# A change to a kernel

A Trainium2 kernel in Tile. Each change is traced through the code before it is run; then its result is given, and at the end why.

## The inputs

From the reference program:

~~~python
kernel_name = 'mk_macaron_d2_jaxref_r8_f4e529'
~~~

The reference program's inputs, by name, type and shape:

~~~text
L0_attn_x: float32 [8, 256, 128]
L0_attn_W_dq: float32 [128, 32]
L0_attn_W_uq: float32 [32, 128]
L0_attn_W_dkv: float32 [128, 32]
L0_attn_W_uk: float32 [32, 128]
L0_attn_W_uv: float32 [32, 128]
L0_attn_W_o: float32 [128, 128]
L0_ffn_norm_weight: float32 [128]
L0_ffn_router_weight: float32 [8, 128]
L0_ffn_gate_up_weight: float32 [8, 704, 128]
L0_ffn_down_weight: float32 [8, 128, 352]
L0_ffn_residual_alpha: float32 []
L1_attn_gate_W: float32 [1152, 128]
L1_attn_value_W: float32 [128, 128]
L1_attn_gamma: float32 [128]
L1_attn_beta: float32 [128]
L1_ffn_W_r: float32 [128, 128]
L1_ffn_W_k: float32 [128, 128]
L1_ffn_W_v: float32 [128, 128]
L1_ffn_mu_r: float32 [128]
L1_ffn_mu_k: float32 [128]
~~~

## The kernel

This version passes the check below. Parts that the changes do not touch are left out, as marked.

~~~python
from contextlib import ExitStack
import concourse.bass as bass
import concourse.tile as tile
from concourse import mybir
from concourse.masks import make_identity
from concourse._compat import with_exitstack
F32 = mybir.dt.float32
BF16 = mybir.dt.bfloat16
F16 = mybir.dt.float16
I32 = mybir.dt.int32
U32 = mybir.dt.uint32
AF = mybir.ActivationFunctionType
ALU = mybir.AluOpType
AX = mybir.AxisListType
PSUM = bass.MemoryType.PSUM
DRAM = bass.MemoryType.DRAM
P = 128
NG = 4
GT = 4
S = 256
E = 8
HID = 352
NT = NG * GT
NH2 = 2
HT = NT // NH2
NS = 23
HC = (0, 128, 224)
ROUND = float(3 * 2**22)
NH = 16
DK = 8
DC = 32
SHIFTS = (0, -32, -16, -4, -1, 1, 4, 16, 32)
PAD = 32
# ... lines 34 to 42 stand in the diff
    ps = ctx.enter_context(tc.tile_pool(name="ps", bufs=8, space=PSUM))
    def ctile(name, shape, dtype=F32):
        return const.tile(shape, dtype, tag=name, name=name)
# ... lines 46 to 100 stand in the diff
    nc.gpsimd.memset(before, 1.0)
    nc.gpsimd.affine_select(
        out=before, in_=before, compare_op=ALU.is_gt, fill=0.0, base=0,
        pattern=[[1, P]], channel_multiplier=-1,
# ... lines 105 to 107 left out
    same_e = ctile("same_e", [P, E], BF16)
# ... lines 109 to 116 left out
        pattern=[[E, HT], [0, E]], channel_multiplier=-1,
    )
    iota_r = ctile("iota_r", [P, P], F16)
    nc.gpsimd.iota(
        iota_r, pattern=[[1, P]], base=0, channel_multiplier=0, allow_small_or_imprecise_dtypes=True
    )
    iota_t = ctile("iota_t", [P, NS])
    nc.gpsimd.iota(
        iota_t, pattern=[[1, NS]], base=0, channel_multiplier=0, allow_small_or_imprecise_dtypes=True
    )
    iota_e = ctile("iota_e", [P, E])
    nc.gpsimd.iota(
        iota_e, pattern=[[1, E]], base=0, channel_multiplier=0, allow_small_or_imprecise_dtypes=True
    )
    tok1 = ctile("tok1", [P, HT])
    nc.gpsimd.iota(
        tok1, pattern=[[P, HT]], base=1, channel_multiplier=1, allow_small_or_imprecise_dtypes=True
    )
    minus_half = ctile("minus_half", [P, 2 * HT])
    nc.gpsimd.memset(minus_half, -0.5)
    euler = ctile("euler", [P, HT])
# ... lines 138 to 158 stand in the diff
        st = wk.tile([P, GT, 6], F32, tag="st", name="st", bufs=3)
        mv = wk.tile([P, GT, 2], F32, tag="mv", name="mv", bufs=3)
        for t in range(GT):
            nc.vector.bn_stats(st[:, t, :], src[:, t, :])
        for t in range(GT):
            nc.vector.bn_aggr(mv[:, t, :], st[:, t, :])
        n = 2 if moe else 1
        vv = wk.tile([P, n, GT], F32, tag=f"vv{n}", name="vv", bufs=3)
# ... lines 167 to 171 left out
        rs = wk.tile([P, n, GT], F32, tag=f"rs{n}", name="rs", bufs=3)
# ... lines 173 to 176 left out
    def normalise(dst, src, mv, rs, k=0):
# ... lines 178 to 182 left out
    def transposed(src, n=GT):
        pt = bank([P, GT, P], "pt")
        for t in range(n):
            nc.tensor.transpose(pt[:, t, :], src[:, t, :], ident)
        return pt
    def layer_norm_T(g):
        mv, rs = stats(x[g])
        y = wk.tile([P, GT, P], F32, tag="y", name="y")
        normalise(y, x[g], mv, rs)
        return transposed(y)
    def moe_layer(n):
        r = {
            "rows": [
                dram.tile([HT * P, P], F32, name=f"rows{n}{h}", tag=f"rows{n}{h}")
                for h in range(NH2)
            ],
# ... lines 199 to 271 stand in the diff
        hs = slice(HT * h, HT * h + HT)
        top, which = r["top"][:, hs, :], r["which"][:, hs, :]
        wf = wk.tile([P, 2, HT, 1], F32, tag="wf", name="wf")
        nc.vector.tensor_copy(wf, which[:, :, 0:2].rearrange("p t c -> p c t").unsqueeze(3))
        shape = [P, 2, HT, E]
        oh = wk.tile(shape, F32, tag="oh", name="oh")
        nc.vector.tensor_tensor(
            oh, wf.to_broadcast(shape), iota_e.unsqueeze(1).unsqueeze(1).to_broadcast(shape),
            ALU.is_equal,
        )
        m = wk.tile([P, HT * E], BF16, tag="m", name="m")
# ... lines 283 to 292 stand in the diff
        nc.tensor.matmul(flat, lhsT=before, rhs=m, start=True, stop=False)
# ... lines 294 to 309 stand in the diff
        nc.vector.tensor_scalar(nt, nt, ROUND, ROUND, ALU.add, ALU.subtract)
        end = wk.tile([P, E], F32, tag="end", name="end")
        nc.vector.tensor_tensor_scan(end, one8, nt, 0.0, ALU.mult, ALU.add)
        base = wk.tile([P, E], F32, tag="base", name="base")
        nc.vector.tensor_tensor(base, end, nt, ALU.subtract)
        nc.vector.tensor_scalar(base, base, float(P), None, ALU.mult)
        slot = wk.tile([P, HT, E], F32, tag="slot", name="slot")
# ... lines 317 to 329 left out
        row = wk.tile([P, 2 * HT], F32, tag="row", name="row")
# ... lines 331 to 334 left out
        nc.vector.tensor_tensor(
            hit, iota_t.unsqueeze(1).to_broadcast(wide), tl.unsqueeze(2).to_broadcast(wide),
            ALU.is_equal,
        )
        val = wk.tile(wide, F16, tag="val", name="val", bufs=1)
        for c in range(2):
            cs = slice(HT * c, HT * c + HT)
            nc.vector.tensor_tensor(
# ... lines 343 to 358 stand in the diff
            end[0:1, 0 : E - 1].unsqueeze(1).to_broadcast([1, NS, E - 1]), ALU.is_ge,
        )
# ... lines 361 to 383 stand in the diff
                i = i0 + j
                nc.gpsimd.indirect_dma_start(
# ... lines 386 to 483 stand in the diff
            if gc < 4:
# ... lines 485 to 499 stand in the diff
    BLOCKS = ((0, 0), (1, 0), (1, 1))
# ... lines 501 to 514 stand in the diff
            kT = now["wk"].tile([P, 4, GT * P], F32, tag="kT", name="kT")
            for b in range(2):
                seq[2 * g + b].update(cT=cT, qT=qT, kT=kT, va=va[g % 2], t=2 * b)
        def heads_in(g, h2):
            cT, qT, kT = (seq[2 * g][n] for n in ("cT", "qT", "kT"))
# ... lines 520 to 543 left out
        def batch(units):
            work = []
            for kind, n in units:
                i, k = divmod(n, 6)
                for j in (2 * (k % 2), 2 * (k % 2) + 1):
                    work.append((kind, i, k // 2, j, bank([P, 4, P], "sc")))
            for kind, i, block, j, sc in work:
                q, k = BLOCKS[block]
                if q == k:
                    mask = mask_q if kind == "max" else mask_k
                    nc.tensor.matmul(sc, lhsT=ident_b, rhs=mask, start=True, stop=False)
            for hg in range(4):
                for kind, i, block, j, sc in work:
                    q, k = BLOCKS[block]
                    r = slice(32 * j, 32 * j + 32)
                    qs = seq[i]["qT"][r, hg, bass.ts(seq[i]["t"] + q, P)]
                    ks = seq[i]["kT"][r, hg, bass.ts(seq[i]["t"] + k, P)]
                    lhsT, rhs = (qs, ks) if kind == "max" else (ks, qs)
                    nc.tensor.matmul(
                        sc[:, hg, :], lhsT=lhsT, rhs=rhs, start=(q != k),
                        stop=(q != k or hg == 3),
                    )
            for kind, i, block, j, sc in work:
                if kind == "max":
                    if block == 0:
                        dst = mpad[i % 2][0][:, :, j, DK]
                    else:
                        if "tmp" not in seq[i]:
                            seq[i]["tmp"] = wk.tile([P, 2, 4, 4], F32, tag="mtmp", name="mtmp")
                        dst = seq[i]["tmp"][:, block - 1, j, :]
                    nc.vector.tensor_reduce(out=dst, in_=sc, axis=AX.X, op=ALU.max, negate=True)
                else:
                    if block not in seq[i]:
# ... lines 577 to 588 stand in the diff
            dst = seq[i]["qT"][:, :, bass.ts(seq[i]["t"] + q, P)]
            nc.vector.tensor_tensor(dst, dst, pm, ALU.add)
        def values(i, q):
            po = bank([P, 4, P], "po")
            for hg in range(4):
                for k in range(q + 1):
                    for j in range(4):
                        nc.tensor.matmul(
                            po[32 * j : 32 * j + 32, hg, :],
                            lhsT=seq[i]["va"][:, seq[i]["t"] + k, 4 * hg + j, :],
                            rhs=seq[i][q + k][:, j, hg, :], start=(k == 0), stop=(k == q),
                        )
# ... lines 601 to 610 stand in the diff
                seq[i]["o"][:, q, :].rearrange("p (h j d) -> p h j d", h=4, d=DK),
                pa[:, :, :, 0:DK], ri.to_broadcast([P, 4, 4, DK]), ALU.mult,
            )
        def turn_out(i):
            pt = transposed(seq[i]["o"], 2)
            oT = wk.tile([P, 2, P], F32, tag="oT", name="oT")
            nc.scalar.copy(oT, pt[:, 0:2, :])
            seq[i]["oT"] = oT
        def add_out(i):
            pr = bank([P, 2, P], "pr")
            for q in range(2):
                nc.tensor.matmul(
                    pr[:, q, :], lhsT=seq[i]["oT"][:, q, :], rhs=wo, start=True, stop=True
                )
            dst = x[i // 2][:, seq[i]["t"] : seq[i]["t"] + 2, :]
            nc.vector.tensor_tensor(dst, dst, pr, ALU.add)
        follow = {}
# ... lines 628 to 683 stand in the diff
        nc.gpsimd.memset(yT[:, :, 0:1], 0.0)
        nc.scalar.copy(yT[:, :, 1 : S + 1], pt.rearrange("p (b t) d -> p b (t d)", b=2))
        cur, prev = yT[:, :, 1 : S + 1], yT[:, :, 0:S]
        df = now["wk"].tile([P, 2, S], F32, tag="w5", name="df")
        nc.gpsimd.tensor_tensor(df, cur, prev, ALU.subtract)
        xk = wk.tile([P, 2, S], F32, tag="xk", name="xk")
        nc.vector.scalar_tensor_tensor(xk, df, mu_k, prev, ALU.mult, ALU.add)
        xr = now["wk"].tile([P, 2, S], F32, tag="xr", name="xr")
# ... lines 692 to 700 left out
        rk = now["wk"].tile([P, GT * P], F32, tag="w1", name="rk", bufs=3)
        nc.scalar.activation(rk, pk, AF.Relu)
        ka = now["wk"].tile([P, GT * P], F32, tag="w2", name="ka")
        nc.gpsimd.tensor_tensor(ka, rk, rk, ALU.mult)
        r = now["wk"].tile([P, GT, P], F32, tag="w4", name="r")
# ... lines 706 to 709 left out
        rv = now["wk"].tile([P, GT, P], F32, tag="w3", name="rv")
# ... lines 711 to 716 left out
        pt = layer_norm_T(g)
        yT = wk.tile([P, GT * P], F32, tag="nT", name="yT", bufs=3)
        nc.scalar.copy(yT, pt.rearrange("p t d -> p (t d)"))
        return yT
    def shift_body(g, yT):
# ... lines 722 to 725 left out
        vT = now["wk"].tile([P, 2, S + 2 * PAD], F32, tag="w6", name="vT")
# ... lines 727 to 730 left out
        for n, s in enumerate(SHIFTS):
# ... lines 732 to 736 left out
            gs = now["wk"].tile([P, 2, S], F32, tag="w1", name="gs", bufs=3)
# ... lines 738 to 741 left out
            if on not in acc:
                acc[on] = now["wk"].tile([P, 2, S], F32, tag="w4" if on == "vector" else "w5", name=f"acc_{on}")
                eng.tensor_tensor(acc[on], gs, shifted, ALU.mult)
            else:
                pd = now["wk"].tile([P, 2, S], F32, tag="w2" if on == "vector" else "w3", name=f"pd_{on}")
# ... lines 747 to 749 left out
        po = bank([P, GT, P], "po")
        flat = acc["vector"].rearrange("p b s -> p (b s)")
        for t in range(GT):
            nc.tensor.transpose(po[:, t, :], flat[:, bass.ts(t, P)], ident)
        mv, rs = stats(po)
        z = wk.tile([P, GT, P], F32, tag="y", name="z")
        normalise(z, po, mv, rs)
        shape = [P, GT, P]
# ... lines 758 to 800 stand in the diff
            if 2 < i + 1 < len(todo):
                if i + 1 == NG - 1:
# ... lines 803 to 811 stand in the diff
    import numpy as np
    import concourse.bacc as bacc
# ... lines 814 to 841 stand in the diff
    for name, v in host.items():
        v = np.ascontiguousarray(v)
        arrays[f"in_{name}"] = v
        args[name] = nc.dram_tensor(
            f"in_{name}", v.shape, mybir.dt.from_np(v.dtype), kind="ExternalInput"
        ).ap()
    out = nc.dram_tensor("out_0", (NG * GT * P, P), F32, kind="ExternalOutput").ap()
# ... lines 849 to 852 left out
~~~

## The check

Each version is built for the chip and then run in the instruction-level simulator with its race detector on. The run must end, and the outputs must be finite and agree with the reference within bounds. A version can fail by a data race, a semaphore race, a deadlock, NaN or inf, wrong values, a read of memory that it has not written, or a refusal by the build. The simulator fills memory that was never written with NaN and refuses most reads of bytes that still belong to an earlier tile. Tile gives a tile its slot at its first write; tiles of one tag take their slots in the order in which the code first writes them, while other ready work may be reordered; a deadlock over slots is found when the kernel is built.

## Change 1, to the kernel above

~~~diff
--- before.py
+++ after.py
@@ -34,9 +34,33 @@
 NEG = -1e30
 LN_EPS = 1e-5
 RMS_EPS = 1e-6
+class InOrder:
+    def __init__(self, tc, engine):
+        self.tc, self.engine, self.last, self.on = tc, engine, None, True
+    def __getattr__(self, name):
+        do = getattr(self.engine, name)
+        def issue(*args, **kw):
+            ins = do(*args, **kw)
+            if self.on:
+                self.tc.keep_in_program_order(ins)
+            self.last = ins
+            return ins
+        return issue
+    def value_load(self, *args, **kw):
+        with self.tc.issue_after(self.last.ins):
+            return self.engine.value_load(*args, **kw)
+class Engines:
+    def __init__(self, tc):
+        self.nc = tc.nc
+        self.all = []
+        for name in ("tensor", "vector", "scalar", "gpsimd", "sync"):
+            setattr(self, name, InOrder(tc, getattr(tc.nc, name)))
+            self.all.append(getattr(self, name))
+    def __getattr__(self, name):
+        return getattr(self.nc, name)
 @with_exitstack
 def tile_macaron(ctx: ExitStack, tc: tile.TileContext, a: dict, out: bass.AP):
-    nc = tc.nc
+    nc = Engines(tc)
     const = ctx.enter_context(tc.tile_pool(name="const", bufs=1))
     wk = ctx.enter_context(tc.tile_pool(name="wk", bufs=2))
     dram = ctx.enter_context(tc.tile_pool(name="dram", bufs=1, space=DRAM))
@@ -46,55 +70,40 @@
     x = [ctile(f"x{g}", [P, GT, P]) for g in range(NG)]
     xv = a["x"].rearrange("(g t p) d -> g p t d", p=P, t=GT)
     nc.sync.dma_start(out=x[0], in_=xv[0])
-    norm_w = ctile("norm_w", [P, 1])
-    nc.scalar.dma_start(out=norm_w, in_=a["norm_w"])
-    router = ctile("router", [P, E])
-    nc.scalar.dma_start(out=router, in_=a["routerT"])
-    ha = ctile("ha", [P, 1])
-    nc.scalar.dma_start(out=ha, in_=a["alpha"].partition_broadcast(P))
+    few = ctile("few", [P, E + 4])
+    nc.scalar.dma_start(out=few, in_=a["few"])
+    router, norm_w, ha = few[:, 0:E], few[:, E : E + 1], few[:, E + 1 : E + 2]
+    mu_r, mu_k = few[:, E + 2 : E + 3], few[:, E + 3 : E + 4]
+    nc.sync.dma_start(out=x[1], in_=xv[1])
     gu = ctile("gu", [P, E, 2 * HID])
     dw = ctile("dw", [P, E, len(HC), P])
     nc.vector.memset(dw[0:32, :, 2, :], 0.0)
-    for g in range(1, NG):
+    half = E // 2
+    nc.sync.dma_start(out=gu[:, 0:half, :], in_=a["guT"][:, 0:half, :])
+    nc.sync.dma_start(out=dw[:, :, 0:2, :], in_=a["dwT"][:, :, 0:2, :])
+    nc.sync.dma_start(out=dw[32:P, :, 2, :], in_=a["dwT"][32:P, :, 2, :])
+    nc.sync.dma_start(out=gu[:, half:E, :], in_=a["guT"][:, half:E, :])
+    for g in range(2, NG):
         nc.sync.dma_start(out=x[g], in_=xv[g])
-    for e in range(E):
-        nc.sync.dma_start(out=gu[:, e, :], in_=a["guT"][e])
-        nc.scalar.dma_start(
-            out=dw[:, e, 0:2, :], in_=a["dwT"][e, 0:256, :].rearrange("(c p) d -> p c d", p=P)
-        )
-        nc.scalar.dma_start(out=dw[32:P, e, 2, :], in_=a["dwT"][e, 256:352, :])
-    wd = ctile("wd", [P, 2, 2 * DC])
-    for k in range(2):
-        nc.sync.dma_start(out=wd[:, k, 0:DC], in_=a["W_dq"])
-        nc.sync.dma_start(out=wd[:, k, DC : 2 * DC], in_=a["W_dkv"])
-    wu = ctile("wu", [P, P])
-    for k in range(2):
-        nc.sync.dma_start(out=wu[2 * DC * k : 2 * DC * k + DC, :], in_=a["W_uq"])
-        nc.sync.dma_start(out=wu[2 * DC * k + DC : 2 * DC * (k + 1), :], in_=a["W_uk"])
-    wuv = ctile("wuv", [2 * DC, P])
-    nc.sync.dma_start(out=wuv[DC : 2 * DC, :], in_=a["W_uv"])
-    wo = ctile("wo", [P, P])
-    nc.sync.dma_start(out=wo, in_=a["W_o"])
-    wr = ctile("wr", [P, P])
-    nc.sync.dma_start(out=wr, in_=a["WrT"])
-    wkk = ctile("wkk", [P, P])
-    nc.sync.dma_start(out=wkk, in_=a["WkT"])
-    wv = ctile("wv", [P, P])
-    nc.sync.dma_start(out=wv, in_=a["WvT"])
-    mu_r = ctile("mu_r", [P, 1])
-    nc.sync.dma_start(out=mu_r, in_=a["mu_r"])
-    mu_k = ctile("mu_k", [P, 1])
-    nc.sync.dma_start(out=mu_k, in_=a["mu_k"])
-    vw = ctile("vw", [P, P])
-    nc.sync.dma_start(out=vw, in_=a["valueT"])
-    gw = ctile("gw", [P, len(SHIFTS) * P])
-    nc.sync.dma_start(out=gw, in_=a["gateT"])
+    parts = {}
+    width = 0
+    for name, n in (
+        ("wd", 4 * DC), ("wup", 4 * P), ("wuv", P), ("wo", P), ("wr", P), ("wkk", P), ("wv", P),
+        ("vw", P), ("gw", len(SHIFTS) * P),
+    ):
+        parts[name] = slice(width, width + n)
+        width += n
+    rest = ctile("rest", [P, width])
+    wd, wup, wuv, wo, wr, wkk, wv, vw, gw = (rest[:, c] for c in parts.values())
+    wup = wup.rearrange("p (h r) -> p h r", r=32)
     gamma = ctile("gamma", [P, P])
-    nc.sync.dma_start(out=gamma, in_=a["gamma"].partition_broadcast(P))
     beta = ctile("beta", [P, P])
-    nc.sync.dma_start(out=beta, in_=a["beta"].partition_broadcast(P))
+    def load_rest():
+        nc.sync.dma_start(out=rest, in_=a["rest"])
+        nc.sync.dma_start(out=gamma, in_=a["gamma"].partition_broadcast(P))
+        nc.sync.dma_start(out=beta, in_=a["beta"].partition_broadcast(P))
     ident = ctile("ident", [P, P])
-    make_identity(nc, ident)
+    make_identity(tc.nc, ident)
     ident_b = ctile("ident_b", [P, P], BF16)
     nc.vector.tensor_copy(ident_b, ident)
     before = ctile("before", [P, P], BF16)
@@ -138,21 +147,36 @@
     nc.gpsimd.memset(euler, 2.718281828459045)
     one8 = ctile("one8", [P, E])
     nc.vector.memset(one8, 1.0)
-    onerow = ctile("onerow", [P, 1])
-    nc.vector.tensor_reduce(
-        out=onerow, in_=ident.rearrange("p (j r) -> p j r", r=32)[:, :, DK], axis=AX.X, op=ALU.add
-    )
     nc.vector.tensor_scalar(ha, ha, -0.5, 2.0, ALU.max, ALU.min)
     nc.vector.tensor_scalar(ha, ha, 0.5, None, ALU.mult)
+    spare = ctile("spare", [P, 1])
+    nc.scalar.activation(spare, one8[:, 0:1], AF.Silu)
+    onerow = ctile("onerow", [P, 1])
     mask_q = ctile("mask_q", [P, 4, P], BF16)
     mask_k = ctile("mask_k", [P, 4, P], BF16)
-    wup = ctile("wup", [P, NH, 32])
     va = [ctile(f"va{k}", [P, GT, NH, 32]) for k in range(2)]
     mpad = [[ctile(f"mpad{b}{q}", [P, 4, 4, 32]) for q in range(2)] for b in range(2)]
+    def later_constants():
+        nc.vector.tensor_reduce(
+            out=onerow, in_=ident.rearrange("p (j r) -> p j r", r=32)[:, :, DK], axis=AX.X,
+            op=ALU.add,
+        )
+        for mask, step in ((mask_q, -1), (mask_k, 1)):
+            nc.gpsimd.memset(mask, 0.0)
+            yield
+            nc.gpsimd.affine_select(
+                out=mask, in_=mask, compare_op=ALU.is_ge, fill=NEG, base=0,
+                pattern=[[0, 4], [step, P]], channel_multiplier=-step,
+            )
+            yield
+        for v in va:
+            nc.gpsimd.memset(v[:, :, :, DK:32], 1.0)
+            yield
+        for row in mpad:
+            for m in row:
+                nc.gpsimd.memset(m, 0.0)
+                yield
     now = {}
-    def later(what, *args, **kw):
-        pin(what(*args, **kw))
-    pin = tc.keep_in_program_order
     def bank(shape, name):
         return ps.tile(shape, F32, tag="b", name=name)
     def stats(src, moe=False):
@@ -199,73 +223,68 @@
             "ys": [
                 dram.tile([NS * P, P], F32, name=f"ys{n}{h}", tag=f"ys{n}{h}") for h in range(NH2)
             ],
-            "take": [], "expert": [],
+            "take": [], "expert": [], "ready": set(),
         }
         for name, shape, dtype in (
             ("top", [P, NT, 8], F32), ("which", [P, NT, 8], U32), ("w", [P, NT, 2], F32),
             ("slot", [P, NH2, 2 * HT], U32), ("ab", [P, 2, NT], F32), ("mv", [P, NT, 2], F32),
-            ("rs", [P, NH2, 2, HT], F32), ("nb", [P, NT], F32),
+            ("rs", [P, 2, NT], F32),
         ):
             r[name] = ctile(f"{name}{n}", shape, dtype)
         for h in range(NH2):
             r["take"].append(ctile(f"take{n}{h}", [P, NS], U32))
             r["expert"].append(ctile(f"expert{n}{h}", [1, NS], I32))
         return r
-    def moe_norms(h, r):
-        hs = slice(HT * h, HT * h + HT)
-        mv, rs = r["mv"][:, hs, :], r["rs"][:, h]
-        st = wk.tile([P, HT, 6], F32, tag="st8", name="st", bufs=1)
-        for i in range(HT):
-            nc.vector.bn_stats(st[:, i, :], x[2 * h + i // GT][:, i % GT, :])
-        for i in range(HT):
-            nc.vector.bn_aggr(mv[:, i, :], st[:, i, :])
-        vv = wk.tile([P, 2, HT], F32, tag="vv2", name="vv")
-        nc.vector.tensor_scalar(vv[:, 0, :], mv[:, :, 1], LN_EPS, None, ALU.add)
+    def moe_route(g, r):
+        gs = slice(GT * g, GT * g + GT)
+        mv, rs = r["mv"][:, gs, :], r["rs"][:, 1, gs]
+        st = wk.tile([P, GT, 6], F32, tag="st", name="st", bufs=3)
+        for t in range(GT):
+            nc.vector.bn_stats(st[:, t, :], x[g][:, t, :])
+        yield
+        for t in range(GT):
+            nc.vector.bn_aggr(mv[:, t, :], st[:, t, :])
+        vv = wk.tile([P, GT], F32, tag="vvr", name="vv")
         nc.vector.tensor_scalar(
-            vv[:, 1, :], mv[:, :, 1], 1.0 + RMS_EPS, LN_EPS * RMS_EPS, ALU.mult, ALU.add
-        )
-        nc.gpsimd.tensor_tensor(
-            rs, vv, minus_half.rearrange("p (n t) -> p n t", n=2), ALU.pow
-        )
-        nc.vector.scalar_tensor_tensor(
-            r["nb"][:, hs], mv[:, :, 0], -1.0, rs[:, 1, :], ALU.mult, ALU.mult
-        )
-        nc.vector.tensor_scalar(r["ab"][:, 0, hs], rs[:, 0, :], 0.5, 1.0, ALU.mult, ALU.add)
-        nc.vector.scalar_tensor_tensor(
-            r["ab"][:, 1, hs], mv[:, :, 0], -0.5, rs[:, 0, :], ALU.mult, ALU.mult
-        )
-        yield
-    def moe_route(g, r):
+            vv, mv[:, :, 1], 1.0 + RMS_EPS, LN_EPS * RMS_EPS, ALU.mult, ALU.add
+        )
+        nc.gpsimd.tensor_tensor(rs, vv, minus_half[:, 0:GT], ALU.pow)
+        yield
+        nb = wk.tile([P, GT], F32, tag="nb", name="nb")
+        nc.vector.scalar_tensor_tensor(nb, mv[:, :, 0], -1.0, rs, ALU.mult, ALU.mult)
         n = wk.tile([P, GT, P], F32, tag="y", name="n")
-        for t in range(GT):
-            i = GT * g + t
-            sc = r["rs"][:, g // 2, 1, i % HT : i % HT + 1]
+        for t in (1, 0, 3, 2):
             if t % 2 == 0:
                 nc.vector.tensor_scalar(
-                    n[:, t, :], x[g][:, t, :], r["mv"][:, i, 0:1], sc, ALU.subtract, ALU.mult
+                    n[:, t, :], x[g][:, t, :], mv[:, t, 0:1], rs[:, t : t + 1],
+                    ALU.subtract, ALU.mult,
                 )
             else:
                 nc.scalar.activation(
-                    n[:, t, :], x[g][:, t, :], AF.Identity, bias=r["nb"][:, i : i + 1], scale=sc
+                    n[:, t, :], x[g][:, t, :], AF.Identity, bias=nb[:, t : t + 1],
+                    scale=rs[:, t : t + 1],
                 )
         nc.sync.dma_start(
             out=r["rows"][g // 2].rearrange("(g t p) d -> g p t d", p=P, t=GT)[g % 2], in_=n
         )
         yield
         pt = transposed(n)
-        nT = wk.tile([P, GT * P], F32, tag="nTr", name="nT", bufs=1)
+        nT = wk.tile([P, GT * P], F32, tag="nTr", name="nT", bufs=2)
         nc.scalar.activation(nT, pt.rearrange("p t d -> p (t d)"), AF.Copy, scale=norm_w)
+        yield
         pl = bank([P, GT, E], "pl")
         for t in range(GT):
             nc.tensor.matmul(
                 pl[:, t, :], lhsT=nT[:, bass.ts(t, P)], rhs=router, start=True, stop=True
             )
+        yield
         lg = wk.tile([P, GT, E], F32, tag="lg", name="lg")
         nc.vector.tensor_copy(lg, pl)
-        yield
         for t in range(GT):
             i = GT * g + t
             nc.vector.max(r["top"][:, i, :], lg[:, t, :])
+        for t in range(GT):
+            i = GT * g + t
             nc.vector.max_index(r["which"][:, i, :], r["top"][:, i, :], lg[:, t, :])
         yield
     def moe_plan(h, r):
@@ -283,10 +302,16 @@
         nc.vector.tensor_tensor(
             m.rearrange("p (t e) -> p t e", e=E), oh[:, 0], oh[:, 1], ALU.add
         )
+        dl = wk.tile([P, HT], F32, tag="dl", name="dl")
+        nc.vector.tensor_tensor(dl, top[:, :, 1], top[:, :, 0], ALU.subtract)
+        yield
         pc = bank([HT * E, P], "pc")
         nc.tensor.matmul(pc, lhsT=m, rhs=ones_b, start=True, stop=True)
         sums = wk.tile([HT * E, P], BF16, tag="sums", name="sums")
         nc.scalar.copy(sums, pc)
+        ex = wk.tile([P, HT], F32, tag="ex", name="ex")
+        nc.gpsimd.tensor_tensor(ex, euler, dl, ALU.pow)
+        yield
         pp = bank([P, HT + 1, E], "pp")
         nc.tensor.matmul(pp[:, HT, :], lhsT=sums, rhs=same_e[0 : HT * E], start=True, stop=True)
         flat = pp.rearrange("p t e -> p (t e)")[:, 0 : HT * E]
@@ -294,16 +319,6 @@
         nc.tensor.matmul(
             flat, lhsT=sums, rhs=earlier.rearrange("p t e -> p (t e)"), start=False, stop=True
         )
-        dl = wk.tile([P, HT], F32, tag="dl", name="dl")
-        nc.vector.tensor_tensor(dl, top[:, :, 1], top[:, :, 0], ALU.subtract)
-        ex = wk.tile([P, HT], F32, tag="ex", name="ex")
-        nc.gpsimd.tensor_tensor(ex, euler, dl, ALU.pow)
-        den = wk.tile([P, HT], F32, tag="den", name="den")
-        nc.vector.tensor_scalar(den, ex, 1.0, None, ALU.add)
-        nc.vector.reciprocal(den, den)
-        w = r["w"][:, hs, :]
-        nc.vector.tensor_scalar(w[:, :, 0], den, ha, None, ALU.mult)
-        nc.vector.tensor_tensor(w[:, :, 1], ex, w[:, :, 0], ALU.mult)
         yield
         nt = wk.tile([P, E], F32, tag="nt", name="nt")
         nc.vector.tensor_scalar(nt, pp[:, HT, :], 63.5, 1.0 / P, ALU.add, ALU.mult)
@@ -343,16 +358,21 @@
                 val[:, cs, :], hit[:, cs, :],
                 tok1.unsqueeze(2).to_broadcast([P, HT, NS]), ALU.mult,
             )
+        yield
         pi = bank([P, NS], "pi")
-        for i in range(2 * HT):
-            at = wk.tile([P, P], F16, tag="at", name="at", bufs=4)
-            nc.vector.tensor_scalar(at, iota_r, row[:, i : i + 1], None, ALU.is_equal)
-            nc.tensor.matmul(
-                pi, lhsT=at, rhs=val[:, i, :], start=(i == 0), stop=(i == 2 * HT - 1)
-            )
-            if i % 4 == 3:
+        ats = []
+        for i in range(2 * HT + GT):
+            if i >= GT:
+                nc.tensor.matmul(
+                    pi, lhsT=ats[i - GT], rhs=val[:, i - GT, :], start=(i == GT),
+                    stop=(i == 2 * HT + GT - 1),
+                )
+            if i < 2 * HT:
+                at = wk.tile([P, P], F16, tag="at", name="at", bufs=2 * GT)
+                nc.vector.tensor_scalar(at, iota_r, row[:, i : i + 1], None, ALU.is_equal)
+                ats.append(at)
+            if i % GT == GT - 1:
                 yield
-        nc.vector.tensor_scalar(r["take"][h], pi, -1.0, 0.0, ALU.add, ALU.max)
         le = wk.tile([1, NS, E - 1], F32, tag="le", name="le")
         nc.vector.tensor_tensor(
             le, iota_t[0:1, :].unsqueeze(2).to_broadcast([1, NS, E - 1]),
@@ -361,23 +381,39 @@
         ef = wk.tile([1, NS], F32, tag="ef", name="ef")
         nc.vector.tensor_reduce(out=ef, in_=le, axis=AX.X, op=ALU.add)
         nc.vector.tensor_copy(r["expert"][h], ef)
+        nc.vector.tensor_scalar(r["take"][h], pi, -1.0, 0.0, ALU.add, ALU.max)
+        r["ready"].add(h)
+        yield
         nc.vector.tensor_copy(r["slot"][:, h, :], s)
+        den = wk.tile([P, HT], F32, tag="den", name="den")
+        nc.vector.tensor_scalar(den, ex, 1.0, None, ALU.add)
+        nc.vector.reciprocal(den, den)
+        w = r["w"][:, hs, :]
+        nc.vector.tensor_scalar(w[:, :, 0], den, ha, None, ALU.mult)
+        nc.vector.tensor_tensor(w[:, :, 1], ex, w[:, :, 0], ALU.mult)
+        vl = wk.tile([P, HT], F32, tag="vl", name="vl")
+        nc.vector.tensor_scalar(vl, r["mv"][:, hs, 1], LN_EPS, None, ALU.add)
+        rs = r["rs"][:, 0, hs]
+        nc.gpsimd.tensor_tensor(rs, vl, minus_half[:, 0:HT], ALU.pow)
+        yield
+        nc.vector.tensor_scalar(r["ab"][:, 0, hs], rs, 0.5, 1.0, ALU.mult, ALU.add)
+        nc.vector.scalar_tensor_tensor(
+            r["ab"][:, 1, hs], r["mv"][:, hs, 0], -0.5, rs, ALU.mult, ALU.mult
+        )
         yield
     def moe_half(h, r):
-        yield from moe_norms(h, r)
-        for g in (2 * h, 2 * h + 1):
-            yield from moe_route(g, r)
+        yield from together(moe_route(2 * h, r), moe_route(2 * h + 1, r))
         yield from moe_plan(h, r)
-    def moe_experts(r):
+    def moe_experts(r, sizes, plain):
         held = {}
         tiles = [(h, i) for h in range(NH2) for i in range(NS)]
-        sizes = [[1, 1, 2, 4, 4, 4, 4, 3], [4, 4, 4, 4, 4, 3]]
         batches = [
             (h, sum(sizes[h][:b]), k) for h in range(NH2) for b, k in enumerate(sizes[h])
         ]
-        first = {(h, i): n for n, (h, i, k) in enumerate(batches)}
         last = {(h, i + k - 1): n for n, (h, i, k) in enumerate(batches)}
-        def fetch(n):
+        fetched = []
+        def fetch():
+            n = len(fetched)
             h, i0, k = batches[n]
             xs = wk.tile([P, GT, P], F32, tag="xs", name="xs", bufs=4)
             for j in range(k):
@@ -386,98 +422,107 @@
                     out=xs[:, j, :], out_offset=None, in_=r["rows"][h],
                     in_offset=bass.IndirectOffsetOnAxis(ap=r["take"][h][:, i : i + 1], axis=0),
                 )
-            held[n] = xs
+            fetched.append(xs)
         def ready(n):
             h, i0, k = batches[n]
-            pt = transposed(held[n], k)
+            pt = transposed(fetched[n], k)
             nT = wk.tile([P, GT * P], F32, tag="nT", name="nT", bufs=3)
             nc.scalar.activation(
                 nT[:, : k * P], pt.rearrange("p t d -> p (t d)")[:, : k * P], AF.Copy, scale=norm_w
             )
             for j in range(k):
                 held[h, i0 + j] = nT[:, bass.ts(j, P)]
-        ups = []
-        def up(h, i):
-            nT = held[h, i]
-            with ExitStack() as stack:
-                if len(ups) > 1:
-                    stack.enter_context(tc.issue_after(ups[-2].ins))
-                e = nc.tensor.value_load(r["expert"][h][0:1, i : i + 1], min_val=0, max_val=E - 1)
+        def number(k):
+            h, i = tiles[k]
+            return nc.tensor.value_load(
+                r["expert"][h][0:1, i : i + 1], min_val=0, max_val=E - 1
+            )
+        def up(k, e):
+            nT = held.pop(tiles[k])
             w = gu[:, bass.ds(e, 1), :].rearrange("p o h -> p (o h)")
             pg = bank([P, HID], "pg")
             nc.tensor.matmul(pg, lhsT=nT, rhs=w[:, 0:HID], start=True, stop=True)
             pu = bank([P, HID], "pu")
-            ups.append(
-                nc.tensor.matmul(pu, lhsT=nT, rhs=w[:, HID : 2 * HID], start=True, stop=True)
-            )
+            nc.tensor.matmul(pu, lhsT=nT, rhs=w[:, HID : 2 * HID], start=True, stop=True)
             sg = wk.tile([P, HID], F32, tag="sg", name="sg")
-            nc.scalar.activation(sg, pg, AF.Silu)
             hid = wk.tile([P, HID], F32, tag="hid", name="hid")
-            nc.vector.tensor_tensor(hid, sg, pu, ALU.mult)
-            return e, hid
-        def turn(e, hid):
+            if k < plain:
+                nc.scalar.activation(sg, pg, AF.Tanh, scale=0.5)
+                nc.vector.scalar_tensor_tensor(sg, sg, 1.0, pg, ALU.add, ALU.mult)
+                nc.vector.scalar_tensor_tensor(hid, sg, 0.5, pu, ALU.mult, ALU.mult)
+            else:
+                nc.scalar.activation(sg, pg, AF.Silu)
+                nc.vector.tensor_tensor(hid, sg, pu, ALU.mult)
+            return hid
+        def turn(hid):
             ph = bank([P, len(HC), P], "ph")
             for c, c0 in enumerate(HC):
                 nc.tensor.transpose(ph[:, c, :], hid[:, c0 : c0 + P], ident)
             hT = wk.tile([P, len(HC), P], F32, tag="hT", name="hT")
             nc.scalar.copy(hT, ph)
-            return e, hT
-        def down(h, i, e, hT):
+            return hT
+        def down(e, hT):
             po = bank([P, P], "po")
             w = dw[:, bass.ds(e, 1), :, :].rearrange("p o c d -> p (o c) d")
             for c in range(len(HC)):
                 nc.tensor.matmul(
                     po, lhsT=hT[:, c, :], rhs=w[:, c, :], start=(c == 0), stop=(c == len(HC) - 1)
                 )
+            return po
+        def store(k, po):
+            h, i = tiles[k]
             ys = wk.tile([P, P], F32, tag="ys", name="ys", bufs=4)
             nc.vector.tensor_copy(ys, po)
             nc.sync.dma_start(out=r["ys"][h][i * P : (i + 1) * P, :], in_=ys)
         def begin():
-            fetch(0)
-            fetch(1)
-            fetch(2)
-            yield
+            for _ in range(4):
+                fetch()
             ready(0)
             yield
-        def work(beside):
-            upped, turned = {}, {}
-            for k in range(len(tiles) + 2):
-                if k < len(tiles):
-                    h, i = tiles[k]
-                    n = first.get((h, i))
-                    if n is not None and n + 3 < len(batches):
-                        if batches[n + 3][:2] == (1, 0):
-                            run(beside[0])
-                        fetch(n + 3)
-                    n = last.get((h, i))
-                    if n is not None and n + 1 < len(batches):
-                        ready(n + 1)
-                    upped[k] = up(h, i)
-                if 0 <= k - 1 < len(tiles):
-                    turned[k - 1] = turn(*upped.pop(k - 1))
-                if k - 2 >= 0:
-                    down(*tiles[k - 2], *turned.pop(k - 2))
-                if k < len(tiles) and (h == 0 or (i >= 2 and i % 4 != 3)):
-                    next(beside[h], None)
-                yield
-            for b in beside:
-                run(b)
-        return begin(), work
-    def moe_back(h, r, lag):
+        numbers, upped, turned = {}, {}, {}
+        def step(k, beside=()):
+            if k < len(tiles):
+                if k not in numbers:
+                    numbers[k] = number(k)
+                n = last.get(tiles[k])
+                if n is not None and n + 1 < len(batches):
+                    while len(fetched) < n + 2:
+                        fetch()
+                    ready(n + 1)
+                upped[k] = up(k, numbers[k])
+                if k + 1 < len(tiles) and tiles[k + 1][0] in r["ready"]:
+                    numbers[k + 1] = number(k + 1)
+                if n is not None:
+                    while len(fetched) < min(n + 5, len(batches)) and (
+                        batches[len(fetched)][0] in r["ready"]
+                    ):
+                        fetch()
+            if 0 <= k - 1 < len(tiles):
+                turned[k - 1] = turn(upped.pop(k - 1))
+            po = None
+            if k - 2 >= 0:
+                po = down(numbers.pop(k - 2), turned.pop(k - 2))
+            for work, n in beside:
+                for _ in range(n):
+                    next(work, None)
+            if po is not None:
+                store(k - 2, po)
+        return begin(), step
+    def moe_back(h, r, lag=4):
         due = []
         def weighted(g, c, back):
             for t in range(GT):
                 if c == 0:
                     i = GT * g + t
-                    pin(nc.scalar.activation(
+                    nc.scalar.activation(
                         x[g][:, t, :], x[g][:, t, :], AF.Identity,
                         bias=r["ab"][:, 1, i : i + 1], scale=r["ab"][:, 0, i : i + 1],
-                    ))
+                    )
             for t in range(GT):
-                pin(nc.vector.scalar_tensor_tensor(
+                nc.vector.scalar_tensor_tensor(
                     x[g][:, t, :], back[:, t, :], r["w"][:, GT * g + t, c : c + 1], x[g][:, t, :],
                     ALU.mult, ALU.add,
-                ))
+                )
         for k in range(2 * 2 * GT + lag):
             gc, t = divmod(k, GT)
             g, c = 2 * h + gc // 2, gc % 2
@@ -485,15 +530,23 @@
                 if t == 0:
                     back = wk.tile([P, GT, P], F32, tag="back", name="back", bufs=2)
                 at = HT * c + GT * (g % 2) + t
-                pin(nc.gpsimd.indirect_dma_start(
+                nc.gpsimd.indirect_dma_start(
                     out=back[:, t, :], out_offset=None, in_=r["ys"][h],
                     in_offset=bass.IndirectOffsetOnAxis(ap=r["slot"][:, h, at : at + 1], axis=0),
-                ))
+                )
                 if t == GT - 1:
                     due.append((k + lag, g, c, back))
-            if due and due[0][0] == k:
+            if due and due[0][0] <= k:
                 weighted(*due.pop(0)[1:])
             yield
+    def together(*works):
+        works = list(works)
+        while works:
+            for work in list(works):
+                if next(work, run) is run:
+                    works.remove(work)
+                else:
+                    yield
     def run(work):
         for _ in work:
             pass
@@ -501,14 +554,38 @@
     def attention():
         LAG = 7
         seq = [{} for _ in range(2 * NG)]
-        def norm_in(g):
-            pt = layer_norm_T(g)
+        into = [{} for _ in range(NG)]
+        def in_stats(g):
+            st = wk.tile([P, GT, 6], F32, tag="st", name="st", bufs=3)
+            for t in range(GT):
+                nc.vector.bn_stats(st[:, t, :], x[g][:, t, :])
+            into[g]["st"] = st
+        def in_power(g):
+            mv = wk.tile([P, GT, 2], F32, tag="mv", name="mv", bufs=3)
+            for t in range(GT):
+                nc.vector.bn_aggr(mv[:, t, :], into[g]["st"][:, t, :])
+            vv = wk.tile([P, GT], F32, tag="vva", name="vv")
+            nc.vector.tensor_scalar(vv, mv[:, :, 1], LN_EPS, None, ALU.add)
+            rs = wk.tile([P, GT], F32, tag="rsa", name="rs")
+            nc.gpsimd.tensor_tensor(rs, vv, minus_half[:, 0:GT], ALU.pow)
+            into[g].update(mv=mv, rs=rs)
+        def in_norm(g):
+            mv, rs = into[g]["mv"], into[g]["rs"]
+            y = wk.tile([P, GT, P], F32, tag="y", name="y")
+            for t in range(GT):
+                nc.vector.tensor_scalar(
+                    y[:, t, :], x[g][:, t, :], mv[:, t, 0:1], rs[:, t : t + 1],
+                    ALU.subtract, ALU.mult,
+                )
+            into[g]["y"] = y
+        def in_turn(g):
+            pt = transposed(into[g]["y"])
             yT = wk.tile([P, GT * P], F32, tag="nT", name="yT", bufs=3)
             nc.scalar.copy(yT, pt.rearrange("p t d -> p (t d)"))
+            into[g]["yT"] = yT
+        def in_down(g):
             pc = bank([P, GT * P], "pc")
-            nc.tensor.matmul(
-                pc, lhsT=wd.rearrange("p k c -> p (k c)"), rhs=yT, start=True, stop=True
-            )
+            nc.tensor.matmul(pc, lhsT=wd, rhs=into[g]["yT"], start=True, stop=True)
             cT = wk.tile([P, GT * P], F32, tag="xk", name="cT")
             nc.scalar.copy(cT, pc)
             qT = now["wk"].tile([P, 4, GT * P], F32, tag="qT", name="qT")
@@ -577,12 +654,14 @@
                         seq[i][block] = now["wk"].tile([P, 4, 4, P], F32, tag="ep", name="ep", bufs=4)
                     nc.scalar.activation(seq[i][block][:, j], sc, AF.Exp, scale=DK ** -0.5)
         def greatest(i, q):
-            m = mpad[i % 2][q]
             if q == 1:
                 tmp = seq[i]["tmp"]
                 nc.vector.tensor_tensor(
-                    m[:, :, :, DK].rearrange("p h j -> p j h"), tmp[:, 0], tmp[:, 1], ALU.min
-                )
+                    mpad[i % 2][q][:, :, :, DK].rearrange("p h j -> p j h"), tmp[:, 0], tmp[:, 1],
+                    ALU.min,
+                )
+        def put_greatest(i, q):
+            m = mpad[i % 2][q]
             pm = bank([P, 4, P], "pm")
             for hg in range(4):
                 nc.tensor.transpose(pm[:, hg, :], m[:, hg].rearrange("p j r -> p (j r)"), ident)
@@ -601,10 +680,12 @@
             av = wk.tile([P, 4, P], F32, tag="av", name="av")
             nc.scalar.copy(av, po)
             seq[i]["av"] = av
+        def turn_values(i, q):
+            seq[i]["pa"] = transposed(seq[i]["av"])
         def divide(i, q):
             if q == 0:
                 seq[i]["o"] = wk.tile([P, 2, P], F32, tag="o", name="o")
-            pa = transposed(seq[i]["av"]).rearrange("p h (j r) -> p h j r", r=32)
+            pa = seq[i]["pa"].rearrange("p h (j r) -> p h j r", r=32)
             ri = wk.tile([P, 4, 4, 1], F32, tag="rden", name="rden")
             nc.vector.reciprocal(ri, pa[:, :, :, DK : DK + 1])
             nc.vector.tensor_tensor(
@@ -628,56 +709,57 @@
         def after(kind, n, delay, what, *args):
             follow.setdefault((kind, n), []).append((delay, what, args))
         for i in range(2 * NG):
-            after("max", 6 * i + 1, 1, greatest, i, 0)
-            after("max", 6 * i + 5, 1, greatest, i, 1)
-            after("exp", 6 * i + 1, 1, values, i, 0)
-            after("exp", 6 * i + 1, 2, divide, i, 0)
-            after("exp", 6 * i + 5, 1, values, i, 1)
-            after("exp", 6 * i + 5, 2, divide, i, 1)
-            after("exp", 6 * i + 5, 3, turn_out, i)
-            after("exp", 6 * i + 5, 4, add_out, i)
+            for q, last in ((0, 6 * i + 1), (1, 6 * i + 5)):
+                after("max", last, 1, greatest, i, q)
+                after("max", last, 2, put_greatest, i, q)
+                after("exp", last, 1, values, i, q)
+                after("exp", last, 2, turn_values, i, q)
+                after("exp", last, 3, divide, i, q)
+            after("exp", last, 4, turn_out, i)
+            after("exp", last, 5, add_out, i)
         for g in range(1, NG):
-            after("max", 12 * g - 8, 0, norm_in, g)
-            after("max", 12 * g - 5, 0, heads_in, g, 0)
-            after("max", 12 * g - 4, 0, heads_in, g, 1)
-            after("max", 12 * g - 3, 0, values_in, g)
+            n = 12 * (g - 1)
+            after("max", n, 0, in_stats, g)
+            after("max", n + 1, 0, in_power, g)
+            after("max", n + 3, 0, in_norm, g)
+            after("max", n + 4, 0, in_turn, g)
+            after("max", n + 5, 0, in_down, g)
+            after("max", n + 7, 0, heads_in, g, 0)
+            after("max", n + 8, 0, heads_in, g, 1)
+            after("max", n + 9, 0, values_in, g)
         N = 12 * NG
-        batches = [[("max", n), ("max", n + 1)] for n in range(0, LAG - 1, 2)]
-        batches.append([("max", LAG - 1)])
+        batches = [[("max", n)] for n in range(LAG)]
         batches += [[("max", n), ("exp", n - LAG)] for n in range(LAG, N)]
-        batches.append([("exp", N - LAG)])
-        batches += [[("exp", n), ("exp", n + 1)] for n in range(N - LAG + 1, N, 2)]
+        batches += [[("exp", n)] for n in range(N - LAG, N)]
         def begin():
-            norm_in(0)
-            yield
+            for what in (in_stats, in_power, None, in_norm, in_turn, in_down):
+                if what is not None:
+                    what(0)
+                yield
             heads_in(0, 0)
             yield
             heads_in(0, 1)
+            yield
             values_in(0)
             yield
-        def work(add, then):
-            due = []
-            k = 0
-            while k < len(batches) or due:
-                units = batches[k] if k < len(batches) else []
-                batch(units)
-                for unit in units:
-                    due += [[d, what, args] for d, what, args in follow.get(unit, ())]
-                ready = [d for d in due if d[0] <= 0]
-                due = [d for d in due if d[0] > 0]
-                for d in due:
-                    d[0] -= 1
-                for _, what, args in ready:
-                    what(*args)
-                    if what is add_out and args[0] == NG - 1:
-                        run(add)
-                        add = then
-                next(add, None)
-                if k < len(batches) // 2:
-                    next(add, None)
-                k += 1
-            run(add)
-        return begin(), work
+        due, added = [], set()
+        def step(k):
+            units = batches[k] if k < len(batches) else []
+            if not units and not due:
+                return False
+            batch(units)
+            for unit in units:
+                due.extend([d, what, args] for d, what, args in follow.get(unit, ()))
+            ready = [d for d in due if d[0] <= 0]
+            due[:] = [d for d in due if d[0] > 0]
+            for d in due:
+                d[0] -= 1
+            for _, what, args in ready:
+                what(*args)
+                if what is add_out:
+                    added.add(args[0])
+            return True
+        return begin(), step, added, LAG
     def mix_prep(g):
         pt = layer_norm_T(g)
         yT = now["wk"].tile([P, 2, S + 1], F32, tag="w6", name="yTs")
@@ -758,43 +840,75 @@
         nc.gpsimd.tensor_tensor(x[g], x[g], beta.unsqueeze(1).to_broadcast(shape), ALU.add)
         nc.vector.tensor_tensor(z, z, gamma.unsqueeze(1).to_broadcast(shape), ALU.mult)
         nc.vector.tensor_tensor(x[g], x[g], z, ALU.add)
-    def both(*works):
-        for work in works:
-            yield from work
     r0, r1 = moe_layer(0), moe_layer(1)
     with tc.tile_pool(name="wka", bufs=2) as own:
         now["wk"] = own
         run(moe_half(0, r0))
-        begin, experts = moe_experts(r0)
+        load_rest()
+        begin, tile_step = moe_experts(r0, [[1, 1, 2, 4, 4, 4, 4, 3], [4, 4, 4, 4, 4, 3]], 0)
         run(begin)
-        later(nc.gpsimd.memset, mask_q, 0.0)
-        later(
-            nc.gpsimd.affine_select, out=mask_q, in_=mask_q, compare_op=ALU.is_ge, fill=NEG, base=0,
-            pattern=[[0, 4], [-1, P]], channel_multiplier=1,
-        )
-        later(nc.gpsimd.memset, mask_k, 0.0)
-        later(
-            nc.gpsimd.affine_select, out=mask_k, in_=mask_k, compare_op=ALU.is_ge, fill=NEG, base=0,
-            pattern=[[0, 4], [1, P]], channel_multiplier=-1,
-        )
-        later(nc.gpsimd.memset, wup, 0.0)
-        nc.vector.tensor_copy(wup[:, :, 0:DK], wu.rearrange("p (h d) -> p h d", d=DK))
-        for v in va:
-            later(nc.gpsimd.memset, v[:, :, :, DK:32], 1.0)
-        for row in mpad:
-            for m in row:
-                later(nc.gpsimd.memset, m, 0.0)
-        begin, attend = attention()
-        run(experts([moe_half(1, r0), both(moe_back(0, r0, 4), begin)]))
-        begin, experts = moe_experts(r1)
-        attend(moe_back(1, r0, 6), both(moe_half(0, r1), begin))
-        run(experts([moe_half(1, r1), moe_back(0, r1, 4)]))
+        route = moe_half(1, r0)
+        constants = later_constants()
+        back = moe_back(0, r0)
+        begin, attend, added, lag = attention()
+        at = 0
+        for k in range(2 * NS + 2):
+            i = k - NS
+            if i < 0:
+                if 1 not in r0["ready"]:
+                    beside = [(route, 1 + k % 2)]
+                else:
+                    beside = [(route, 1), (constants, 2)]
+            elif i < 3:
+                beside = [(route, 1), (constants, 2)]
+            else:
+                beside = [(back, 2), (begin, 1 if i > 9 else 0)]
+            tile_step(k, beside)
+            if i > 18 and at < lag:
+                attend(at)
+                at += 1
+        back = moe_back(1, r0)
+        route = moe_half(0, r1)
+        begin, tile_step = moe_experts(r1, [[4, 4, 4, 4, 4, 3], [4, 4, 4, 4, 4, 3]], 10)
+        k = 0
+        begun = None
+        while attend(at):
+            for _ in range(3):
+                next(back, None)
+            if {0, 1, 2, 3} <= added:
+                if 0 not in r1["ready"]:
+                    for _ in range(1 + at % 2):
+                        next(route, None)
+                elif begun is None:
+                    run(route)
+                    run(begin)
+                    begun = at
+                elif at > begun + 1:
+                    tile_step(k)
+                    k += 1
+            at += 1
+        route = moe_half(1, r1)
+        back = moe_back(0, r1)
+        for k in range(k, 2 * NS + 2):
+            i = k - NS
+            if i < 0:
+                tile_step(k, [(route, 2)])
+                if i == -2:
+                    run(route)
+            elif i < 3:
+                tile_step(k)
+            else:
+                tile_step(k, [(back, 2)])
+    for engine in nc.all:
+        engine.on = False
     with tc.tile_pool(name="wkt", bufs=2) as own:
         now["wk"] = own
-        back = moe_back(1, r1, 8)
+        back = moe_back(1, r1, 6)
         todo = [(mix_prep, mix_body, g) for g in range(NG)]
         todo += [(shift_prep, shift_body, g) for g in range(NG)]
         todo += [(mix_prep, mix_out, g) for g in range(NG)]
+        for _ in range(16):
+            next(back)
         ready = [todo[0][0](0), todo[1][0](1)]
         for i, (_, body, g) in enumerate(todo):
             prepared = ready.pop(0)
@@ -803,9 +917,6 @@
                     run(back)
                 ready.append(todo[i + 1][0](todo[i + 1][2]))
             body(g, prepared)
-            if i < NG - 1:
-                for _ in range(8):
-                    next(back, None)
             if i == 1:
                 ready.append(todo[2][0](2))
 def kernel(**inputs):
@@ -814,28 +925,37 @@
     from concourse.bass_utils import run_bass_kernel_spmd
     def given(name):
         return np.asarray(inputs[name])
+    x = given("L0_attn_x")
+    guT = given("L0_ffn_gate_up_weight").transpose(2, 0, 1)
+    down = given("L0_ffn_down_weight").transpose(2, 0, 1)
+    dwT = np.zeros((P, E, len(HC), P), down.dtype)
+    for c, c0 in enumerate(HC):
+        dwT[:, :, c, :] = down[c0 : c0 + P]
+    up = np.zeros((4, DC, NH, 32), x.dtype)
+    for k, name in enumerate(("W_uq", "W_uk")):
+        up[k::2, :, :, :DK] = given("L0_attn_" + name).reshape(DC, NH, DK)
+    values = np.zeros((P, P), x.dtype)
+    values[DC : 2 * DC] = given("L0_attn_W_uv")
+    few = np.zeros((P, E + 4), x.dtype)
+    few[:, 0:E] = given("L0_ffn_router_weight").T
+    few[:, E] = given("L0_ffn_norm_weight")
+    few[:, E + 1] = given("L0_ffn_residual_alpha")
+    few[:, E + 2] = given("L1_ffn_mu_r")
+    few[:, E + 3] = given("L1_ffn_mu_k")
     host = {
-        "x": given("L0_attn_x").reshape(-1, P),
-        "W_dq": given("L0_attn_W_dq"),
-        "W_dkv": given("L0_attn_W_dkv"),
-        "W_uq": given("L0_attn_W_uq"),
-        "W_uk": given("L0_attn_W_uk"),
-        "W_uv": given("L0_attn_W_uv"),
-        "W_o": given("L0_attn_W_o"),
-        "norm_w": given("L0_ffn_norm_weight").reshape(P, 1),
-        "routerT": given("L0_ffn_router_weight").T,
-        "guT": given("L0_ffn_gate_up_weight").transpose(0, 2, 1),
-        "dwT": given("L0_ffn_down_weight").transpose(0, 2, 1),
-        "alpha": given("L0_ffn_residual_alpha").reshape(1),
-        "gateT": given("L1_attn_gate_W").T,
-        "valueT": given("L1_attn_value_W").T,
+        "x": x.reshape(-1, P),
+        "few": few,
+        "guT": guT,
+        "dwT": dwT,
+        "rest": np.concatenate(
+            [given("L0_attn_W_dq"), given("L0_attn_W_dkv")] * 2
+            + [up.reshape(P, NH * 32), values, given("L0_attn_W_o"), given("L1_ffn_W_r").T,
+               given("L1_ffn_W_k").T, given("L1_ffn_W_v").T, given("L1_attn_value_W").T,
+               given("L1_attn_gate_W").T],
+            axis=1,
+        ),
         "gamma": given("L1_attn_gamma"),
         "beta": given("L1_attn_beta"),
-        "WrT": given("L1_ffn_W_r").T,
-        "WkT": given("L1_ffn_W_k").T,
-        "WvT": given("L1_ffn_W_v").T,
-        "mu_r": given("L1_ffn_mu_r").reshape(P, 1),
-        "mu_k": given("L1_ffn_mu_k").reshape(P, 1),
     }
     nc = bacc.Bacc("TRN2", target_bir_lowering=False, num_devices=1)
     arrays, args = {}, {}
~~~

### Trace

1. Inventory, in diff order.
 - `InOrder`/`Engines` wrap the five engines. Every op is pinned in program order while `on`, and `value_load` follows `self.last`.
 - Loads: `few` [P,12]; `guT`/`dwT` in partition-major layout; `rest` [P,2560] with slices `wd`..`gw`; `load_rest()`.
 - `later_constants` generator; `spare` activation.
 - `r["rs"]` becomes [P,2,NT], `nb` becomes a pool tile, and `ready` is a set.
 - `moe_route`, `moe_plan`: new yields, tags `vvr`, `nb`, `vl`, `nTr` bufs 2, `at` bufs 8.
 - `moe_experts`: `number`, `up` with Tanh for k<plain, `store`, `step`.
 - `moe_back` lag; `together`.
 - Attention: split input steps, `put_greatest`, `turn_values`, new delays, `step`.
 - Main schedule; tail with pins off; host packing.

2. Host packing. `rest` widths are 128+512+6*128+1152 = 2560. The concatenation gives [dq,dkv]*2 = 128, `up` 512, values 128, W_o, W_r, W_k, W_v, value, gate 1152, in the same order as `parts`. `up[k::2]` puts uq in row blocks 0 and 2 and uk in 1 and 3, as the old `wu` did, with columns 8..31 zero as the old memset gave. `values[DC:2*DC]` keeps rows 32..63. Layout agrees.

3. Is `dw` chunk 2 right? Host chunk 2 is rows 224..351. Only partitions 32..127 are loaded (rows 256..351), and `nc.vector.memset(dw[0:32, :, 2, :], 0.0)` zeroes the overlap. Chunks 0 and 1 cover 0..255. `guT` [D,E,2HID] matches `gu`.

4. Tanh form: (tanh(pg/2)+1)*pg, then *0.5*pu, equals silu(pg)*pu. Each vector instruction has one PSUM tensor (`pg`, then `pu`), within the rule of the Trainium skill's "PSUM — Partial Sum Buffer" page that a second PSUM input would read as zeros.

5. Yields of a half: two `moe_route` at 6 each make 12. `moe_plan` prints 3 up to `pp`, 1 after `val`, 5 in the loop (i=3,7,11,15,19), 1 after `ready`, then 2. So `ready` is added before about the 22nd yield; lines 317-334 are partly unseen. In the first phase 1,2,1,2,... gives 22 nexts by k=14. Tile 23's batch (index 8) is needed by k=22, when n=7, so `take` and `expert` are already written. `slot`, `w` and `ab` follow: 8 trips plus i<3 give at least 11 nexts more.

6. The at loop: matmul i-4 reads `ats[i-GT]` with start at i==4 and stop at i==19. At most 5 of the 8 `at` slots are live, and `pi` is read after the loop. Indices close.

7. Constants need 11 nexts. From k=16 through 25 there are 20, so masks, `va`, `mpad` and `onerow` are written before `begin` reaches heads at i=16 and attend(0) at i=19.

8. Is x final when attention reads it? `back` starts at i=3, 2 per trip. The last ys of half 0 is stored at k=24 (i=1). g=0, c=1 is due at 11, reached at i=8; `in_stats(0)` is at i=10. g=1 ends at 19, i=12; `in_stats(1)` is in attend(0), i=19. `begin` has 9 yields, i=10..18, finishing exactly before attend(0). Six attends run (i=19..24), so at=6. Then 3 nexts per step finish x[2] (12 nexts) by at=9 before `in_stats(2)` at 12, and x[3] by at=12 before 24.

9. Attention order. put_greatest(i,0) is at step 6i+3, and exp of block 0 starts at 6i+7. put_greatest(i,1) is at 6i+7, after that step's batch, which reads q=0 only; q=1 exps start at 6i+9. Does a later group overwrite `qT` early? Last exp of group g is step 12g+18; heads of g+2 come at 12g+19. values_in(g) at 12g-3 overwrites `va[g%2]`, whose last reader was step 12g-5. The order holds, though lines 520-543 are unseen.

10. Second MoE layer. add_out(3) falls at 18+17 = 35. From there 1 or 2 nexts reach `ready` near at=50; `run(route)`, `run(begin)`, tile steps at 52..59. Attend ends after add_out(7) at 59. So k=8 on leaving. Two nexts per tile and `run(route)` at k=21 precede the half 1 fetch at k=22. `moe_half(1, r1)` reads x[2], x[3] after attend finished.

11. Could pinned order deadlock over slots? `xs` bufs 4: a fetch to n+5 comes after ready(n+1) read its tile, leaving batches n+2..n+4, three live. `nT` bufs 3: at i=15 the current batch, the next one, and yT from i=14 are exactly 3, and `in_down` follows. `hid` and `hT` have 2 live each. `ep`: blocks 1 and 2 of i plus block 0 of i+1, three of 4. `back` with lag 4: the weight of tile 0 at k=7 precedes tile 2 at k=8.

12. PSUM: `pa` is held from turn_values to divide. Worst batch: 4 `sc` + `pa` + one `pl` = 6 of 8. `pi` or `pp` replaces the `pl` tiles later. `po` held across `beside` has only route or input banks beside it. Does holding `pi` across many later banks block? Slots come from a free pool, so a long hold costs one bank and no cycle.

13. Tail: lag 6 makes the third `back` tile's first gather (k=8) precede the weighting of tile 0 (k=9). Pins are off, and that weighting needs only the first tile's gathers, so it can issue and release the slot. After 16 nexts (k=15) x[2] is complete (due 13) before `todo[2][0](2)`; `run(back)` completes x[3]. Total yields 22, so no StopIteration.

14. SBUF space. Growth: `nTr` +2048, `at` +1024, small tiles about +350; removed `wu` 512, small constants and `st8`/`vv2` about 550. Net about +2.3 KiB. Visible constants come to about 87100 bytes, `wka` 65536, `wk` roughly 59500 to 60500. That is about 212100 to 213100 against about 208 KiB. Unprinted tiles in 317-334 stop an exact total, so this is no finding but stays a real risk.

15. `few` slices: `ha` is updated in place on its own column after the load, and Tile orders it. `value_load` uses `self.last.ins`; earlier tensor ops exist by then. In `together`, `next(work, run) is run` detects exhaustion, as generators yield None.

16. Weighing: no data order, value or slot fault follows from the printed lines. The riskiest new access is the half 1 fetch and `number(k + 1)` at the half boundary, closed by `tiles[k + 1][0] in r["ready"]` and `run(route)` at i == -2. The remaining doubt is the SBUF total, then an unseen builder cycle. The forecast is a pass.

Verdict before the run: it passes the check (chance of passing: 70 in 100).

### Result

The version passed the check. It also gave the right result on a Trainium2 chip.

## Why change 1 passed

A near version read memory that it had not written, or went out of bounds:

~~~text
RuntimeError: Attempt to read data for sbuf tensor take11_158 (id: 59) accessed memory that's uninitialized
~~~

From that version to this one:

~~~diff
--- before.py
+++ after.py
@@ -893,7 +893,9 @@
             i = k - NS
             if i < 0:
-                tile_step(k, [(route, 1 + k % 2)])
+                tile_step(k, [(route, 2)])
+                if i == -2:
+                    run(route)
             elif i < 3:
-                tile_step(k, [(route, 1)])
+                tile_step(k)
             else:
                 tile_step(k, [(back, 2)])
~~~

The tightest place is the second layer's half 1. In `step`, `while len(fetched) < n + 2: fetch()` has no test of `r["ready"]`. In the near version it fetches batch 6 at k=22, which gathers through `r["take"][1]`, before `beside` runs. The printed code gives 12 yields from the two `moe_route` and 10 in `moe_plan` up to the one after `r["ready"].add(h)`, so `take` is written on the 22nd `next` if the left-out lines hold no yield.

The last loop starts at k=8. The near version's `1 + k % 2` over k=8 to 21 gives 21 calls, at least one too few. Its message, a read of uninitialised `take11`, fits layer 1, half 1; the reading instruction is not named, but the gather in `fetch` is the only printed reader of `take`. In this version `(route, 2)` reaches 22 calls at k=18, and `if i == -2: run(route)` finishes the plan at k=21 whatever the phase.

The deciding rule is about issue order: Tile can order a read only after a write that was already issued in the program. Pinning the order cannot supply a missing one. The first layer keeps `1 + k % 2` safely because it starts at k=0 and has 22 calls by k=14.

The trace in hindsight. Step 10 decided it, with the count in step 5: k=8 on entry, then two calls per tile and `run(route)`. Step 16 named the right access.

Step 7 is false in "Constants need 11 nexts": four mask yields, two for `va` and four for `mpad` make 10, and the last memset comes before the tenth. Step 1 is too broad in "Every op is pinned": `make_identity(tc.nc, ident)` bypasses the wrappers.

The pass settles the space doubt of step 14 and the slot and bank questions of steps 11 and 12 for this build. Steps 5, 9 and 14 leaned partly on left-out lines.

To carry over. Where a generator that produces indices is advanced by a per-trip count beside a loop that fetches through them, count its calls from the loop's real starting index up to the first unguarded fetch, and check that the write is issued before it.
